# A change to a kernel

A Trainium2 kernel in Tile for eight cores. Each change is traced through the code before it is run; then its result is given, and at the end why.

## The inputs

From the reference program:

~~~python
kernel_name = 'mk_adj_preln_d2_adj_r2_2b9f6e'
~~~

The reference program's inputs, by name, type and shape, before any split over the cores:

~~~text
x: bfloat16 [3327, 256]
adj: bfloat16 [3327, 3327]
L0_gnn_W_sa: bfloat16 [256, 256]
L0_gnn_a_sa: bfloat16 [1, 512]
L0_gnn_W_gcnb: bfloat16 [256, 256]
L0_gnn_b_gcnb: bfloat16 [256]
L0_gnn_Wa: bfloat16 [1, 512]
L0_gnn_ba: bfloat16 [1]
L0_gnn_Wb: bfloat16 [1, 512]
L0_gnn_bb: bfloat16 [1]
L1_gnn_W: bfloat16 [256, 256]
L1_gnn_b: bfloat16 [256]
~~~

## The kernel

This version passes the check below.

~~~python
from concourse import mybir
import concourse.bass as bass
from concourse.masks import make_identity
BF = mybir.dt.bfloat16
F32 = mybir.dt.float32
U16 = mybir.dt.uint16
ALU = mybir.AluOpType
ACT = mybir.ActivationFunctionType
N = 3327
D = 256
R = 416
HX = 262
CH = [(0, 128), (128, 128), (256, 128), (384, 32)]
H1 = 256
W2 = R - H1
EPS = 1e-5
BIG = 32768.0
def input_shard_spec():
    return {}
def kernel(tc, ins, outs):
    with tc.sbuf_pool(name="sb", bufs=1) as sb, tc.psum_pool(name="ps", bufs=1) as ps, tc.manual_schedule():
        def group(name, w):
            return [sb.tile([128, 8, w], BF, name=f"{name}{c}", tag=f"{name}{c}") for c in range(3)] + [
                sb.tile([128, 2, w], BF, name=f"{name}3", tag=f"{name}3")]
        hg, h2g, og = group("hg", HX), group("h2g", D), group("og", D)
        with tc.collective(replica_groups=[list(range(8))], shared_outs=[t[:] for t in hg + h2g + og], sems=12) as cc:
            body(tc, ins, outs, sb, ps, cc, hg, h2g, og)
        out = outs[0]
        sp, act = tc.nc.sync, tc.nc.scalar
        for c in range(3):
            sp.dma_start(out=out[0:7 * R, :].rearrange("(r l) f -> l r f", l=R)[c * 128:(c + 1) * 128],
                         in_=og[c][:, 0:7, :])
            act.dma_start(out=out[2911 + c * 128:2911 + (c + 1) * 128, :], in_=og[c][:, 7, :])
        for r in range(8):
            o = r * R + 384 - (r == 7)
            act.dma_start(out=out[o:o + 32, :].rearrange("(t p) f -> p t f", t=2),
                          in_=og[3][r * 16:(r + 1) * 16, :, :])
def body(tc, ins, outs, sb, ps, cc, hg, h2g, og):
    nc = tc.nc
    x, adj = ins["x"], ins["adj"]
    pe, dve, act, pool, sp = nc.tensor, nc.vector, nc.scalar, nc.gpsimd, nc.sync
    def S(shape, dt, name, tag=None):
        return sb.tile(shape, dt, name=name, tag=tag or name)
    def P(shape, dt, tag, bufs=1):
        return ps.tile(shape, dt, name=f"p_{tag}", tag=tag, bufs=bufs)
    def TR(shape, dt=F32):
        return P(shape, dt, "tr", 3)
    pid = sp.partition_id()
    base = nc.s_assert_within(sp.snap(pid * R - (pid + 1) // 8), 0, N - R,
                               skip_runtime_bounds_check_because="pid is in range(8)")
    rows = S([12, 128], BF, "rows")
    act.dma_start(out=rows[0:4, :], in_=ins["L0_gnn_a_sa"][0, :].rearrange("(q p) -> q p", p=128))
    wsa = S([128, 2, D], BF, "wsa")
    act.dma_start(out=wsa[:], in_=ins["L0_gnn_W_sa"].rearrange("(k p) o -> p k o", p=128))
    act.dma_start(out=rows[4:8, :], in_=ins["L0_gnn_Wa"][0, :].rearrange("(q p) -> q p", p=128))
    act.dma_start(out=rows[8:12, :], in_=ins["L0_gnn_Wb"][0, :].rearrange("(q p) -> q p", p=128))
    dum = S([1, 1], F32, "dum")
    dve.memset(dum[:], 0.0)
    act.activation(dum[:], dum[:], ACT.Exp)
    xo = S([128, 4, D], BF, "xo")
    sp.dma_start(out=xo[:, 0:3, :], in_=x[bass.ds(base, 384), :].rearrange("(c p) f -> p c f", p=128))
    sp.dma_start(out=xo[:32, 3, :], in_=x[bass.ds(base + 384, 32), :])
    A = [S([104, 4, 832], BF, f"A{b}") for b in range(4)]
    pool.memset(A[3][:, :, R:R + 1], 0.0)
    def load_adj(b):
        segs = [(0, 832 * b, 832)] if b < 3 else [(0, 2496, 416), (417, 2912, 415)]
        for o, s, n in segs:
            sp.dma_start(out=A[b][:, :, o:o + n],
                         in_=adj[bass.ds(base, R), s:s + n].rearrange("(c p) f -> p c f", p=104))
    load_adj(0)
    load_adj(1)
    wb = S([128, 2, 258], BF, "wb")
    brow = S([1, 258], BF, "brow")
    w1 = S([128, 2, D], BF, "w1")
    b1bc = S([128, D], BF, "b1bc")
    def late_loads():
        load_adj(2)
        load_adj(3)
        sp.dma_start(out=wb[:, :, 0:D], in_=ins["L0_gnn_W_gcnb"].rearrange("(k p) o -> p k o", p=128))
        sp.dma_start(out=brow[:, 0:D], in_=ins["L0_gnn_b_gcnb"][:].rearrange("(a f) -> a f", a=1))
        sp.dma_start(out=brow[:, D:D + 1], in_=ins["L0_gnn_ba"][:].rearrange("(a f) -> a f", a=1))
        sp.dma_start(out=brow[:, D + 1:D + 2], in_=ins["L0_gnn_bb"][:].rearrange("(a f) -> a f", a=1))
        sp.dma_start(out=w1[:], in_=ins["L1_gnn_W"].rearrange("(k p) o -> p k o", p=128))
        sp.dma_start(out=b1bc[:], in_=ins["L1_gnn_b"][:].partition_broadcast(128))
    ident = S([128, 128], BF, "ident")
    make_identity(nc, ident[:])
    identf = S([128, 128], F32, "identf")
    make_identity(nc, identf[:])
    ones = S([128, 1], BF, "ones")
    pool.memset(ones[:], 1.0)
    onesf = S([128, 1], F32, "onesf")
    pool.memset(onesf[:], 1.0)
    one_row = S([1, 128], BF, "one_row")
    pool.memset(one_row[:], 1.0)
    zrow = S([1, 512], BF, "zrow")
    pool.memset(zrow[:], 0.0)
    mhalf = S([128, 4], F32, "mhalf")
    pool.memset(mhalf[:], -0.5)
    hx = S([128, 4, HX], BF, "hx")
    pool.memset(hx[:, :, D:D + 2], 1.0)
    def zero_bank(t):
        pe.matmul(t, zrow[:, 0:128], zrow[:], start=True, stop=False, skip_group_check=True)
    rt = TR([128, 12], BF)
    pe.transpose(rt[:], rows[:], ident[:12, :12])
    rc = S([128, 12], BF, "rc")
    dve.tensor_copy(rc[:], rt[:])
    wT = S([128, 2, D], BF, "wT")
    wtp = TR([128, 2, D], BF)
    for oc in range(2):
        for k in range(2):
            pe.transpose(wtp[:, oc, k * 128:(k + 1) * 128], wsa[:, k, oc * 128:(oc + 1) * 128], ident[:])
    dve.tensor_copy(wT[:], wtp[:])
    abc = S([128, 4, 128], BF, "abc")
    act.copy(abc[:], rc[:, 0:4].unsqueeze(2).to_broadcast([128, 4, 128]))
    vps = TR([128, 2, D])
    for s in range(2):
        for oc in range(2):
            pe.matmul(vps[:, s, :], abc[:, 2 * s + oc, :], wT[:, oc, :], start=(oc == 0), stop=(oc == 1))
    vbc = S([128, 2, D], F32, "vbc")
    act.copy(vbc[:], vps[:])
    xn = S([128, 4, D], F32, "xn")
    scr = S([128, D], F32, "scr")
    st = S([128, 4, 6], F32, "st")
    mv = S([128, 4, 2], F32, "mv")
    dve.memset(mv[:], 1.0)
    rstd = S([128, 4], F32, "rstd")
    nmr = S([128, 4], F32, "nmr")
    sl = S([128, 4], F32, "sl")
    dve.memset(sl[:], 0.0)
    sr = S([128, 4], F32, "sr")
    ve = S([128, 4], F32, "ve")
    def stats(cs):
        for c in cs:
            n = CH[c][1]
            dve.bn_stats(st[:n, c, :], xo[:n, c, :])
        for c in cs:
            n = CH[c][1]
            dve.bn_aggr(mv[:n, c, :], st[:n, c, :])
        lo, hi = cs[0], cs[-1] + 1
        dve.tensor_scalar(ve[:, lo:hi], mv[:, lo:hi, 1], EPS, None, op0=ALU.add)
        pool.tensor_tensor(rstd[:, lo:hi], ve[:, lo:hi], mhalf[:, lo:hi], op=ALU.pow)
    def shift(lo, hi):
        dve.scalar_tensor_tensor(nmr[:, lo:hi], mv[:, lo:hi, 0], -1.0, rstd[:, lo:hi], op0=ALU.mult, op1=ALU.mult)
    def normed(c, eng):
        n = CH[c][1]
        cs = slice(c, c + 1)
        eng.tensor_scalar(xn[:n, c, :], xo[:n, c, :], rstd[:n, cs], nmr[:n, cs], op0=ALU.mult, op1=ALU.add)
    def relu1(c):
        n = CH[c][1]
        cs = slice(c, c + 1)
        act.activation(hx[:n, c, 0:D], xo[:n, c, :], ACT.Relu, bias=nmr[:n, cs], scale=rstd[:n, cs])
    def right_score(c):
        n = CH[c][1]
        cs = slice(c, c + 1)
        dve.scalar_tensor_tensor(scr[:n, :], xn[:n, c, :], 0.0, vbc[:n, 1, :], op0=ALU.max, op1=ALU.mult,
                                 accum_out=sr[:n, cs])
    def right_score_out(c):
        n = CH[c][1]
        cs = slice(c, c + 1)
        dve.tensor_scalar(hx[:n, c, D + 2:D + 4].bitcast(F32), sr[:n, cs], -0.99, None, op0=ALU.mult)
        act.activation(hx[:n, c, D + 4:D + 6].bitcast(F32), sr[:n, cs], ACT.Exp, scale=-0.01)
    def left_score(c):
        n = CH[c][1]
        dve.scalar_tensor_tensor(scr[:n, :], xn[:n, c, :], 0.0, vbc[:n, 0, :], op0=ALU.max, op1=ALU.mult,
                                 accum_out=sl[:n, c:c + 1])
    def bcast(cc, dst, src, c, sem):
        if c < 3:
            inc = cc.remote_dma_broadcast_einops(dst[c][:].bitcast(U16), src[:, c, :].bitcast(U16), remote_sem=sem,
                                                 repeat="R p f -> S p R f")
        else:
            inc = cc.remote_dma_broadcast_einops(dst[3][:].bitcast(U16).rearrange("p t f -> p (t f)"),
                                                 src[:32, 3, :].bitcast(U16),
                                                 remote_sem=sem, repeat="R (t p) f -> S (R p) (t f)",
                                                 sizes=dict(t=2))
        cc.wait_inc(sem, inc, acquire=[dst[c][:]])
    sems = cc.sems
    wg = S([128, 2, 2], BF, "wg")
    def gate_weights():
        dve.tensor_copy(wb[:, :, D], rc[:, 4:6])
        dve.tensor_copy(wb[:, :, D + 1], rc[:, 8:10])
        dve.tensor_copy(wg[:, :, 0], rc[:, 6:8])
        dve.tensor_copy(wg[:, :, 1], rc[:, 10:12])
    prs = {}
    for b in range(4):
        for c in range(3):
            prs[(b, c)] = [(2 * b, c), (2 * b + 1, c)]
    prs[(None, 3)] = [(0, 3), (1, 3)]
    Ar = S([104, 4, 2, 8, 16], BF, "Ar")
    def gather_rem(b):
        src = A[b][:].rearrange("i c (r l) -> i c r l", l=R)
        for t in range(2):
            lo = 384 + 16 * t
            pool.tensor_copy(Ar[:, :, t, 2 * b:2 * b + 2, :], src[:, :, :, lo:lo + 16])
    adjT, mT = {}, {}
    seq = [(b, c) for b in range(4) for c in range(3)] + [(None, 3)]
    tps = {}
    def transp(p):
        key = seq[p]
        b = key[0]
        tp = TR([128, 2, 512], BF)
        for k, (r, c) in enumerate(prs[key]):
            for ci in range(4):
                if c < 3:
                    off = (r % 2) * R + c * 128
                    src = A[b][:, ci, off:off + 128]
                else:
                    src = Ar[:, ci, r, :, :].rearrange("i r l -> i (r l)")
                pe.transpose(tp[:, k, ci * 104:(ci + 1) * 104], src, ident[:104, :104])
        tps[p] = tp
    def evac(p, eng):
        at = S([128, 2, R], BF, f"adjT{p}")
        if eng is act:
            act.copy(at[:], tps[p][:, :, 0:R])
        else:
            dve.tensor_copy(at[:], tps[p][:, :, 0:R])
        adjT[seq[p]] = at
    def mask(p):
        mt = S([128, 2, R], BF, f"mT{p}")
        dve.tensor_scalar(mt[:], adjT[seq[p]][:], 0.0, -BIG, op0=ALU.is_equal, op1=ALU.mult)
        mT[seq[p]] = mt
    cu = S([128, 4], F32, "cu")
    sln = S([128, R], F32, "sln")
    def left_rows():
        slp = TR([128, R])
        for c, (o, n) in enumerate(CH):
            pe.matmul(slp[:, o:o + n], sl[:n, c:c + 1].to_broadcast([n, 128]), identf[:n, :n], start=True, stop=True)
        act.mul(sln[:], slp[:], -0.99)
        act.activation(cu[:], sl[:], ACT.Exp, scale=0.01)
    hT = S([128, 2, R], BF, "hT")
    def own_hT():
        tp = TR([128, 2, 512], BF)
        for d in range(2):
            for c, (o, n) in enumerate(CH):
                pe.transpose(tp[:, d, o:o + n], hx[:n, c, d * 128:(d + 1) * 128], ident[:n, :n])
        act.copy(hT[:], tp[:, :, 0:R])
    bank = {}
    for t in ("A1", "A2", "E2"):
        bank[t] = P([128, 512], F32, t)
        zero_bank(bank[t][:])
    after_sends = S([32, 1], F32, "after_sends")
    stats([0])
    stats([1, 2, 3])
    transp(0)
    shift(0, 1)
    normed(0, dve)
    relu1(0)
    right_score(0)
    evac(0, act)
    shift(1, 4)
    right_score_out(0)
    normed(1, pool)
    bcast(cc, hg, hx, 0, sems[0])
    relu1(1)
    left_score(0)
    right_score(1)
    normed(2, pool)
    relu1(2)
    right_score_out(1)
    transp(1)
    normed(3, pool)
    bcast(cc, hg, hx, 1, sems[1])
    left_score(1)
    right_score(2)
    relu1(3)
    right_score_out(2)
    bcast(cc, hg, hx, 2, sems[2])
    right_score(3)
    transp(2)
    right_score_out(3)
    bcast(cc, hg, hx, 3, sems[3])
    sp.dma_start(out=after_sends[:], in_=hx[0:32, 3, D + 4:D + 6].bitcast(F32))
    late_loads()
    left_score(2)
    left_score(3)
    evac(1, act)
    transp(3)
    left_rows()
    evac(2, act)
    transp(4)
    evac(3, dve)
    mask(0)
    mask(1)
    mask(2)
    own_hT()
    evac(4, act)
    gather_rem(0)
    gather_rem(1)
    transp(5)
    evac(5, dve)
    mask(3)
    hv = [S([128, 8, 258], BF, f"hv{c}") for c in range(3)] + [S([128, 2, 258], BF, "hv3")]
    A1 = bank["A1"][:].rearrange("p (d n) -> p d n", d=2)
    A2 = bank["A2"][:, 0:2 * W2].rearrange("p (d n) -> p d n", d=2)
    E1 = [P([128, 512], F32, f"E1{c}") for c in range(2)]
    E2 = bank["E2"][:, 0:2 * W2].rearrange("p (d n) -> p d n", d=2)
    T2 = bank["E2"][:, 2 * W2:3 * W2]
    e1, e2 = {}, {}
    ws = {}
    def scores(s, lo, n):
        key = seq[s]
        w = sb.tile([128, 2, n], F32, name="w", tag=f"w{lo}", bufs=2)
        for k, (r, c) in enumerate(prs[key]):
            dve.scalar_tensor_tensor(w[:, k, :], sln[:, lo:lo + n], hg[c][:, r, D + 2:D + 4].bitcast(F32),
                                     mT[key][:, k, lo:lo + n], op0=ALU.add, op1=ALU.min)
        ws[(s, lo)] = w
    def weights(s, lo, n, store):
        e = sb.tile([128, 2, n], BF, name="e", tag=f"e{lo}", bufs=5 if lo == 0 else 9)
        act.activation(e[:], ws[(s, lo)][:], ACT.Exp)
        store[s] = e
    def values(s):
        for r, c in prs[seq[s]]:
            pool.tensor_scalar(hv[c][:, r, :], hg[c][:, r, 0:258], hg[c][:, r, D + 4:D + 6].bitcast(F32), 1.0,
                               op0=ALU.mult, op1=ALU.mult)
    def agg_a(s, dst, lo, n):
        key = seq[s]
        for k, (r, c) in enumerate(prs[key]):
            for d in range(2):
                pe.matmul(dst[:, d, :], hg[c][:, r, d * 128:(d + 1) * 128], adjT[key][:, k, lo:lo + n],
                          start=False, stop=False, skip_group_check=True)
    def agg_e1(s):
        for k, (r, c) in enumerate(prs[seq[s]]):
            for i in range(2):
                pe.matmul(E1[i][:, 0:258], e1[s][:, k, i * 128:(i + 1) * 128], hv[c][:, r, :],
                          start=(s == 0 and k == 0), stop=(s == 12 and k == 1))
    def agg_e2(s):
        for k, (r, c) in enumerate(prs[seq[s]]):
            for d in range(2):
                pe.matmul(E2[:, d, :], hv[c][:, r, d * 128:(d + 1) * 128], e2[s][:, k, :],
                          start=False, stop=False, skip_group_check=True)
    def sum_e2(ss):
        g = 0
        for s in ss:
            for k, (r, c) in enumerate(prs[seq[s]]):
                pe.matmul(T2[32 * g:32 * g + 1, :], hv[c][:, r, D:D + 1], e2[s][:, k, :],
                          start=False, stop=False, skip_group_check=True, tile_position=(0, 32 * g))
                g += 1
    AT = S([128, 2, R], BF, "AT")
    x05 = S([128, 4, D], F32, "x05")
    t1 = S([128, 4, D], F32, "t1")
    g = S([128, 4, 2], F32, "g")
    ET = S([128, 2, R], BF, "ET")
    x1 = S([128, 4, D], F32, "x1")
    y = S([128, 4, D], F32, "y")
    h2 = S([128, 4, D], BF, "h2")
    st2 = S([128, 4, 6], F32, "st2")
    mv2 = S([128, 4, 2], F32, "mv2")
    ve2 = S([128, 4], F32, "ve2")
    rs2 = S([128, 4], F32, "rs2")
    nm2 = S([128, 4], F32, "nm2")
    ca = S([128, 4], F32, "ca")
    gate_weights()
    def gcn_branch(c):
        o, n = CH[c]
        xb = TR([128, 258])
        for d in range(2):
            pe.matmul(xb[:n, :], AT[:, d, o:o + n], wb[:, d, :], start=(d == 0), stop=False, skip_group_check=True)
        pe.matmul(xb[:n, :], one_row[:, :n], brow[:], start=False, stop=False, skip_group_check=True)
        for d in range(2):
            pe.matmul(xb[:n, D:D + 2], hT[:, d, o:o + n], wg[:, d, :], start=False, stop=(d == 1),
                      skip_group_check=True)
        act.activation(g[:n, c, :], xb[:n, D:D + 2], ACT.Tanh, scale=0.5)
        dve.tensor_scalar(g[:n, c, :], g[:n, c, :], 0.5, 0.5, op0=ALU.mult, op1=ALU.add)
        dve.tensor_scalar(t1[:n, c, :], xb[:n, 0:D], g[:n, c, 1:2], None, op0=ALU.mult)
    def gate(c, total):
        n = CH[c][1]
        cs = slice(c, c + 1)
        dve.scalar_tensor_tensor(ca[:n, cs], cu[:n, cs], EPS, total, op0=ALU.mult, op1=ALU.add)
        dve.reciprocal(ca[:n, cs], ca[:n, cs])
        dve.tensor_tensor(ca[:n, cs], g[:n, c, 0:1], ca[:n, cs], op=ALU.mult)
    def attn_branch(c):
        o, n = CH[c]
        cs = slice(c, c + 1)
        xa = TR([128, D])
        for d in range(2):
            pe.matmul(xa[:n, :], ET[:, d, o:o + n], wsa[:, d, :], start=(d == 0), stop=(d == 1))
        dve.scalar_tensor_tensor(y[:n, c, :], xa[:n, :], ca[:n, cs], t1[:n, c, :], op0=ALU.mult, op1=ALU.add)
        act.activation(y[:n, c, :], y[:n, c, :], ACT.Tanh, scale=0.5)
    def norm2(c):
        n = CH[c][1]
        cs = slice(c, c + 1)
        dve.scalar_tensor_tensor(x1[:n, c, :], y[:n, c, :], 0.5, x05[:n, c, :], op0=ALU.mult, op1=ALU.add)
        dve.bn_stats(st2[:n, c, :], x1[:n, c, :])
        dve.bn_aggr(mv2[:n, c, :], st2[:n, c, :])
        dve.tensor_scalar(ve2[:n, cs], mv2[:n, c, 1:2], EPS, None, op0=ALU.add)
        pool.tensor_tensor(rs2[:n, cs], ve2[:n, cs], mhalf[:n, 0:1], op=ALU.pow)
    def norm2_apply(c):
        n = CH[c][1]
        cs = slice(c, c + 1)
        dve.scalar_tensor_tensor(nm2[:n, cs], mv2[:n, c, 0:1], -1.0, rs2[:n, cs], op0=ALU.mult, op1=ALU.mult)
        act.activation(h2[:n, c, :], x1[:n, c, :], ACT.Relu, bias=nm2[:n, cs], scale=rs2[:n, cs])
        bcast(cc, h2g, h2, c, sems[4 + c])
    LAG = 3
    n2, m2 = 0, 0
    def half2_scores():
        nonlocal n2
        if n2 < 13:
            scores(n2, H1, W2)
            n2 += 1
    def half2_weights():
        nonlocal m2
        if m2 < n2:
            weights(m2, H1, W2, e2)
            m2 += 1
    for s in range(13 + LAG):
        p = s + 6
        if p == 10:
            gather_rem(2)
        if p == 12:
            gather_rem(3)
        if s < 13:
            scores(s, 0, H1)
            values(s)
        if p < 13:
            transp(p)
        if s < 13:
            agg_a(s, A1, 0, H1)
        if s >= 1 and s < 14:
            weights(s - 1, 0, H1, e1)
        if p < 13:
            evac(p, dve if p % 2 else act)
        if p - 2 < 13:
            mask(p - 2)
        if s >= 4:
            half2_weights()
            if n2 < 9:
                half2_scores()
        if s == 12:
            act.copy(AT[:, :, 0:H1], A1)
        if s >= LAG:
            agg_e1(s - LAG)
    pool.tensor_scalar(x05[:, 0:2, :], xo[:, 0:2, :], 0.5, 1.0, op0=ALU.add, op1=ALU.mult)
    esb = S([128, 2, D], BF, "esb")
    act.copy(esb[:, 0, :], E1[0][:, 0:D])
    dve.tensor_copy(esb[:, 1, :], E1[1][:, 0:D])
    gcn_branch(0)
    gcn_branch(1)
    for c in range(2):
        gate(c, E1[c][:, D:D + 1])
    def a2e2(s):
        half2_weights()
        half2_scores()
        if s < 13:
            agg_a(s, A2, H1, W2)
        if s >= LAG:
            agg_e2(s - LAG)
            if (s - LAG) % 2 == 1:
                sum_e2([s - LAG - 1, s - LAG])
            elif s - LAG == 12:
                sum_e2([12])
    for s in range(2):
        a2e2(s)
    for c in range(2):
        tp = TR([128, 2, 128], BF)
        for d in range(2):
            pe.transpose(tp[:, d, :], esb[:, c, d * 128:(d + 1) * 128], ident[:])
        if c == 0:
            act.copy(ET[:, :, 0:128], tp[:])
        else:
            dve.tensor_copy(ET[:, :, 128:256], tp[:])
    for s in range(2, 5):
        a2e2(s)
    attn_branch(0)
    attn_branch(1)
    norm2(0)
    norm2(1)
    for s in range(5, 10):
        a2e2(s)
    norm2_apply(0)
    norm2_apply(1)
    pool.tensor_scalar(x05[:, 2:3, :], xo[:, 2:3, :], 0.5, 1.0, op0=ALU.add, op1=ALU.mult)
    pool.tensor_scalar(x05[:32, 3:4, :], xo[:32, 3:4, :], 0.5, 1.0, op0=ALU.add, op1=ALU.mult)
    for s in range(10, 13):
        a2e2(s)
    act.copy(AT[:, :, H1:R], A2)
    for s in range(13, 13 + LAG):
        a2e2(s)
    t2s = S([128, W2], F32, "t2s")
    act.copy(ET[:, :, H1:R], E2)
    dve.tensor_copy(t2s[:], T2)
    gcn_branch(2)
    gcn_branch(3)
    for c in (2, 3):
        o, n = CH[c]
        tcol = TR([128, 1])
        pe.matmul(tcol[:n, :], t2s[:, o - H1:o - H1 + n], onesf[:], start=True, stop=True)
        gate(c, tcol[:n, :])
    attn_branch(2)
    attn_branch(3)
    dp = TR([128, 512])
    zero_bank(dp[:])
    for q in range(0, 13, 2):
        gi = 0
        for s in seq[q:q + 2]:
            for k in range(2):
                pe.matmul(dp[32 * gi:32 * gi + 1, 0:R], ones[:], mT[s][:, k, :], start=False, stop=False,
                          skip_group_check=True, tile_position=(0, 32 * gi))
                gi += 1
    norm2(2)
    norm2(3)
    norm2_apply(2)
    norm2_apply(3)
    degr = S([128, R], F32, "degr")
    act.mul(degr[:], dp[:, 0:R], 1.0 / BIG)
    deg = S([128, 4], F32, "deg")
    dinv = S([128, 4], F32, "dinv")
    deg1 = S([128, 4], F32, "deg1")
    dg = S([128, 4, 128], BF, "dg")
    dcol = TR([128, 4])
    for c, (o, n) in enumerate(CH):
        pe.matmul(dcol[:n, c:c + 1], degr[:, o:o + n], onesf[:], start=True, stop=True)
    for c, (o, n) in enumerate(CH):
        cs = slice(c, c + 1)
        dve.tensor_scalar(deg[:n, cs], dcol[:n, cs], 26.0 * 128.0, 1.0, op0=ALU.add, op1=ALU.max)
        dve.reciprocal(dinv[:n, cs], deg[:n, cs])
        dve.tensor_scalar(deg1[:n, cs], deg[:n, cs], 1.0, None, op0=ALU.add)
        pool.tensor_scalar(dg[:n, c, :n], ident[:n, :n], deg1[:n, cs], 1.0, op0=ALU.mult, op1=ALU.mult)
    CT = S([128, 2, R], BF, "CT")
    ob = S([128, 4, D], BF, "ob")
    z = S([128, 4, D], F32, "z", "xn")
    HALF = [(0, H1), (H1, R)]
    C = [[P([128, 512], F32, t) for t in tt] for tt in (("A1", "E10"), ("E11", "A2"))]
    seq2 = [(b, c) for c in range(3) for b in range(4)] + [(None, 3)]
    def agg2(hf, s, k, start=False, stop=False):
        lo, hi = HALF[hf]
        r, c = prs[seq2[s]][k]
        for d in range(2):
            pe.matmul(C[hf][d][:, 0:hi - lo], h2g[c][:, r, d * 128:(d + 1) * 128], adjT[seq2[s]][:, k, lo:hi],
                      start=start, stop=stop, skip_group_check=True)
    def own2(hf):
        lo, hi = HALF[hf]
        for c in (2 * hf, 2 * hf + 1):
            o, n = CH[c]
            for d in range(2):
                pe.matmul(C[hf][d][:, o - lo:o - lo + n], h2[:n, c, d * 128:(d + 1) * 128], dg[:n, c, :n],
                          start=False, stop=False, skip_group_check=True)
    for s in range(8):
        for k in range(2):
            for hf in range(2):
                agg2(hf, s, k, start=(s == 0 and k == 0))
    own2(0)
    own2(1)
    for hf, (lo, hi) in enumerate(HALF):
        for s in range(8, 13):
            for k in range(2):
                agg2(hf, s, k, stop=(s == 12))
        act.copy(CT[:, 0, lo:hi], C[hf][0][:, 0:hi - lo])
        dve.tensor_copy(CT[:, 1, lo:hi], C[hf][1][:, 0:hi - lo])
        if hf == 0:
            continue
        for c in range(4):
            o, n = CH[c]
            zp = TR([128, D])
            for d in range(2):
                pe.matmul(zp[:n, :], CT[:, d, o:o + n], w1[:, d, :], start=(d == 0), stop=(d == 1))
            dve.scalar_tensor_tensor(z[:n, c, :], zp[:n, :], dinv[:n, c:c + 1], b1bc[:n, :],
                                     op0=ALU.mult, op1=ALU.add)
            dve.scalar_tensor_tensor(ob[:n, c, :], z[:n, c, :], 0.0, x1[:n, c, :], op0=ALU.max, op1=ALU.add)
            bcast(cc, og, ob, c, sems[8 + c])
~~~

## The check

Each version is built for the chip and then run in the instruction-level simulator with its race detector on. The run must end, and the outputs must be finite and agree with the reference within bounds. A version can fail by a data race, a semaphore race, a deadlock, NaN or inf, wrong values, a read of memory that it has not written, or a refusal by the build. The simulator fills memory that was never written with NaN and refuses most reads of bytes that still belong to an earlier tile. Tile gives a tile its slot at its first write; tiles of one tag take their slots in the order in which the code first writes them, while other ready work may be reordered; a deadlock over slots is found when the kernel is built. The race detector takes semaphore waits and drains, with what follows from them, as order. Queue order serves between TensorE's matmuls and transposes, except in the row-tile case below; on another engine it does not order a compute instruction's write after an earlier compute instruction's read, whatever the distance. It also counts as data races, when nothing orders them, two engines on one PSUM bank and 32-partition quadrant, reads included; two matmuls from different row tiles of one tiling mode into one bank and quadrant; and two Pool instructions in which different Q7 cores both read or both write the same 16 partitions, the cores being counted from each operand's start partition. A wait on an engine's compute instruction covers its earlier compute instructions. Most reads of SBUF or PSUM bytes last written under another tensor's name are refused, padding included.

## Change 1, to the kernel above

~~~diff
--- before.py
+++ after.py
@@ -69,12 +69,12 @@
                          in_=adj[bass.ds(base, R), s:s + n].rearrange("(c p) f -> p c f", p=104))
     load_adj(0)
     load_adj(1)
+    load_adj(2)
     wb = S([128, 2, 258], BF, "wb")
     brow = S([1, 258], BF, "brow")
     w1 = S([128, 2, D], BF, "w1")
     b1bc = S([128, D], BF, "b1bc")
     def late_loads():
-        load_adj(2)
         load_adj(3)
         sp.dma_start(out=wb[:, :, 0:D], in_=ins["L0_gnn_W_gcnb"].rearrange("(k p) o -> p k o", p=128))
         sp.dma_start(out=brow[:, 0:D], in_=ins["L0_gnn_b_gcnb"][:].rearrange("(a f) -> a f", a=1))
@@ -130,9 +130,13 @@
     sr = S([128, 4], F32, "sr")
     ve = S([128, 4], F32, "ve")
     def stats(cs):
+        bstats(cs)
+        astats(cs)
+    def bstats(cs):
         for c in cs:
             n = CH[c][1]
             dve.bn_stats(st[:n, c, :], xo[:n, c, :])
+    def astats(cs):
         for c in cs:
             n = CH[c][1]
             dve.bn_aggr(mv[:n, c, :], st[:n, c, :])
@@ -192,7 +196,7 @@
             lo = 384 + 16 * t
             pool.tensor_copy(Ar[:, :, t, 2 * b:2 * b + 2, :], src[:, :, :, lo:lo + 16])
     adjT, mT = {}, {}
-    seq = [(b, c) for b in range(4) for c in range(3)] + [(None, 3)]
+    seq = [(b, c) for c in range(3) for b in range(3)] + [(3, c) for c in range(3)] + [(None, 3)]
     tps = {}
     def transp(p):
         key = seq[p]
@@ -221,14 +225,14 @@
     cu = S([128, 4], F32, "cu")
     sln = S([128, R], F32, "sln")
     def left_rows():
-        slp = TR([128, R])
+        slp = P([128, 512], F32, "E10")
         for c, (o, n) in enumerate(CH):
             pe.matmul(slp[:, o:o + n], sl[:n, c:c + 1].to_broadcast([n, 128]), identf[:n, :n], start=True, stop=True)
-        act.mul(sln[:], slp[:], -0.99)
+        act.mul(sln[:], slp[:, 0:R], -0.99)
         act.activation(cu[:], sl[:], ACT.Exp, scale=0.01)
     hT = S([128, 2, R], BF, "hT")
     def own_hT():
-        tp = TR([128, 2, 512], BF)
+        tp = P([128, 2, 512], BF, "E11")
         for d in range(2):
             for c, (o, n) in enumerate(CH):
                 pe.transpose(tp[:, d, o:o + n], hx[:n, c, d * 128:(d + 1) * 128], ident[:n, :n])
@@ -239,55 +243,63 @@
         zero_bank(bank[t][:])
     after_sends = S([32, 1], F32, "after_sends")
     stats([0])
-    stats([1, 2, 3])
-    transp(0)
+    bstats([1, 2])
     shift(0, 1)
     normed(0, dve)
     relu1(0)
     right_score(0)
-    evac(0, act)
+    right_score_out(0)
+    bstats([3])
+    astats([1, 2, 3])
+    transp(0)
+    transp(3)
+    bcast(cc, hg, hx, 0, sems[0])
     shift(1, 4)
-    right_score_out(0)
     normed(1, pool)
-    bcast(cc, hg, hx, 0, sems[0])
     relu1(1)
     left_score(0)
     right_score(1)
+    right_score_out(1)
     normed(2, pool)
     relu1(2)
-    right_score_out(1)
-    transp(1)
-    normed(3, pool)
     bcast(cc, hg, hx, 1, sems[1])
     left_score(1)
     right_score(2)
+    right_score_out(2)
+    normed(3, pool)
     relu1(3)
-    right_score_out(2)
     bcast(cc, hg, hx, 2, sems[2])
     right_score(3)
-    transp(2)
     right_score_out(3)
     bcast(cc, hg, hx, 3, sems[3])
     sp.dma_start(out=after_sends[:], in_=hx[0:32, 3, D + 4:D + 6].bitcast(F32))
     late_loads()
+    evac(0, act)
+    transp(6)
     left_score(2)
     left_score(3)
+    evac(3, act)
+    transp(1)
+    left_rows()
+    evac(6, dve)
+    mask(0)
     evac(1, act)
-    transp(3)
-    left_rows()
-    evac(2, act)
     transp(4)
-    evac(3, dve)
-    mask(0)
-    mask(1)
-    mask(2)
-    own_hT()
-    evac(4, act)
     gather_rem(0)
     gather_rem(1)
+    own_hT()
+    transp(7)
+    evac(4, dve)
+    mask(1)
+    evac(7, act)
+    transp(2)
+    evac(2, dve)
+    mask(2)
     transp(5)
-    evac(5, dve)
-    mask(3)
+    evac(5, act)
+    transp(8)
+    evac(8, act)
+    gather_rem(2)
     hv = [S([128, 8, 258], BF, f"hv{c}") for c in range(3)] + [S([128, 2, 258], BF, "hv3")]
     A1 = bank["A1"][:].rearrange("p (d n) -> p d n", d=2)
     A2 = bank["A2"][:, 0:2 * W2].rearrange("p (d n) -> p d n", d=2)
@@ -344,6 +356,7 @@
     h2 = S([128, 4, D], BF, "h2")
     st2 = S([128, 4, 6], F32, "st2")
     mv2 = S([128, 4, 2], F32, "mv2")
+    pool.memset(mv2[:], 1.0)
     ve2 = S([128, 4], F32, "ve2")
     rs2 = S([128, 4], F32, "rs2")
     nm2 = S([128, 4], F32, "nm2")
@@ -375,21 +388,25 @@
             pe.matmul(xa[:n, :], ET[:, d, o:o + n], wsa[:, d, :], start=(d == 0), stop=(d == 1))
         dve.scalar_tensor_tensor(y[:n, c, :], xa[:n, :], ca[:n, cs], t1[:n, c, :], op0=ALU.mult, op1=ALU.add)
         act.activation(y[:n, c, :], y[:n, c, :], ACT.Tanh, scale=0.5)
-    def norm2(c):
-        n = CH[c][1]
-        cs = slice(c, c + 1)
-        dve.scalar_tensor_tensor(x1[:n, c, :], y[:n, c, :], 0.5, x05[:n, c, :], op0=ALU.mult, op1=ALU.add)
-        dve.bn_stats(st2[:n, c, :], x1[:n, c, :])
-        dve.bn_aggr(mv2[:n, c, :], st2[:n, c, :])
-        dve.tensor_scalar(ve2[:n, cs], mv2[:n, c, 1:2], EPS, None, op0=ALU.add)
-        pool.tensor_tensor(rs2[:n, cs], ve2[:n, cs], mhalf[:n, 0:1], op=ALU.pow)
-    def norm2_apply(c):
-        n = CH[c][1]
-        cs = slice(c, c + 1)
-        dve.scalar_tensor_tensor(nm2[:n, cs], mv2[:n, c, 0:1], -1.0, rs2[:n, cs], op0=ALU.mult, op1=ALU.mult)
-        act.activation(h2[:n, c, :], x1[:n, c, :], ACT.Relu, bias=nm2[:n, cs], scale=rs2[:n, cs])
-        bcast(cc, h2g, h2, c, sems[4 + c])
-    LAG = 3
+    def norm2(lo, hi):
+        for c in range(lo, hi):
+            n = CH[c][1]
+            dve.scalar_tensor_tensor(x1[:n, c, :], y[:n, c, :], 0.5, x05[:n, c, :], op0=ALU.mult, op1=ALU.add)
+            dve.bn_stats(st2[:n, c, :], x1[:n, c, :])
+        for c in range(lo, hi):
+            n = CH[c][1]
+            dve.bn_aggr(mv2[:n, c, :], st2[:n, c, :])
+        dve.tensor_scalar(ve2[:, lo:hi], mv2[:, lo:hi, 1], EPS, None, op0=ALU.add)
+        pool.tensor_tensor(rs2[:, lo:hi], ve2[:, lo:hi], mhalf[:, lo:hi], op=ALU.pow)
+    def norm2_apply(lo, hi):
+        dve.scalar_tensor_tensor(nm2[:, lo:hi], mv2[:, lo:hi, 0], -1.0, rs2[:, lo:hi], op0=ALU.mult, op1=ALU.mult)
+        for c in range(lo, hi):
+            n = CH[c][1]
+            cs = slice(c, c + 1)
+            act.activation(h2[:n, c, :], x1[:n, c, :], ACT.Relu, bias=nm2[:n, cs], scale=rs2[:n, cs])
+            bcast(cc, h2g, h2, c, sems[4 + c])
+    LAG = 2
+    W2_EARLY = 6
     n2, m2 = 0, 0
     def half2_scores():
         nonlocal n2
@@ -401,54 +418,49 @@
         if m2 < n2:
             weights(m2, H1, W2, e2)
             m2 += 1
-    for s in range(13 + LAG):
-        p = s + 6
-        if p == 10:
-            gather_rem(2)
-        if p == 12:
+    late_t = {4: 9, 5: 10, 6: 11, 8: 12}
+    for s in range(13):
+        scores(s, 0, H1)
+        if s + 3 < 13 and s + 3 < 9 or s >= 7 and s + 2 < 13:
+            mask(s + 3 if s + 3 < 9 else s + 2)
+        if s == 7:
             gather_rem(3)
-        if s < 13:
-            scores(s, 0, H1)
-            values(s)
-        if p < 13:
-            transp(p)
-        if s < 13:
-            agg_a(s, A1, 0, H1)
-        if s >= 1 and s < 14:
+        values(s)
+        if s in late_t:
+            transp(late_t[s])
+        agg_a(s, A1, 0, H1)
+        if s >= 1:
             weights(s - 1, 0, H1, e1)
-        if p < 13:
-            evac(p, dve if p % 2 else act)
-        if p - 2 < 13:
-            mask(p - 2)
-        if s >= 4:
+        if s in late_t:
+            evac(late_t[s], act if s < 8 else dve)
+        if s >= 7:
             half2_weights()
-            if n2 < 9:
+            if n2 < W2_EARLY:
                 half2_scores()
-        if s == 12:
-            act.copy(AT[:, :, 0:H1], A1)
         if s >= LAG:
             agg_e1(s - LAG)
+    weights(12, 0, H1, e1)
+    act.copy(AT[:, :, 0:H1], A1)
+    agg_a(0, A2, H1, W2)
+    agg_a(1, A2, H1, W2)
+    agg_e1(11)
+    agg_a(2, A2, H1, W2)
+    gcn_branch(0)
+    gcn_branch(1)
+    agg_e1(12)
     pool.tensor_scalar(x05[:, 0:2, :], xo[:, 0:2, :], 0.5, 1.0, op0=ALU.add, op1=ALU.mult)
+    def sum_next(s):
+        if s % 2 == 1:
+            sum_e2([s - 1, s])
+        elif s == 12:
+            sum_e2([12])
     esb = S([128, 2, D], BF, "esb")
     act.copy(esb[:, 0, :], E1[0][:, 0:D])
     dve.tensor_copy(esb[:, 1, :], E1[1][:, 0:D])
-    gcn_branch(0)
-    gcn_branch(1)
     for c in range(2):
         gate(c, E1[c][:, D:D + 1])
-    def a2e2(s):
-        half2_weights()
-        half2_scores()
-        if s < 13:
-            agg_a(s, A2, H1, W2)
-        if s >= LAG:
-            agg_e2(s - LAG)
-            if (s - LAG) % 2 == 1:
-                sum_e2([s - LAG - 1, s - LAG])
-            elif s - LAG == 12:
-                sum_e2([12])
-    for s in range(2):
-        a2e2(s)
+    agg_a(3, A2, H1, W2)
+    agg_a(4, A2, H1, W2)
     for c in range(2):
         tp = TR([128, 2, 128], BF)
         for d in range(2):
@@ -457,28 +469,41 @@
             act.copy(ET[:, :, 0:128], tp[:])
         else:
             dve.tensor_copy(ET[:, :, 128:256], tp[:])
-    for s in range(2, 5):
-        a2e2(s)
+    agg_a(5, A2, H1, W2)
+    agg_a(6, A2, H1, W2)
+    half2_scores()
     attn_branch(0)
     attn_branch(1)
-    norm2(0)
-    norm2(1)
-    for s in range(5, 10):
-        a2e2(s)
-    norm2_apply(0)
-    norm2_apply(1)
+    half2_weights()
+    for s in range(0, 3):
+        agg_e2(s)
+        sum_next(s)
+    half2_scores()
+    norm2(0, 2)
+    half2_weights()
+    half2_scores()
+    half2_weights()
+    half2_scores()
+    for s in range(3, 7):
+        agg_e2(s)
+        sum_next(s)
+    norm2_apply(0, 2)
+    for s in range(7, 13):
+        agg_a(s, A2, H1, W2)
+    act.copy(AT[:, :, H1:R], A2)
     pool.tensor_scalar(x05[:, 2:3, :], xo[:, 2:3, :], 0.5, 1.0, op0=ALU.add, op1=ALU.mult)
     pool.tensor_scalar(x05[:32, 3:4, :], xo[:32, 3:4, :], 0.5, 1.0, op0=ALU.add, op1=ALU.mult)
-    for s in range(10, 13):
-        a2e2(s)
-    act.copy(AT[:, :, H1:R], A2)
-    for s in range(13, 13 + LAG):
-        a2e2(s)
+    for s in range(7, 13):
+        half2_weights()
+        half2_scores()
+        agg_e2(s)
+        sum_next(s)
+        if s == 10:
+            gcn_branch(2)
+            gcn_branch(3)
     t2s = S([128, W2], F32, "t2s")
     act.copy(ET[:, :, H1:R], E2)
     dve.tensor_copy(t2s[:], T2)
-    gcn_branch(2)
-    gcn_branch(3)
     for c in (2, 3):
         o, n = CH[c]
         tcol = TR([128, 1])
@@ -495,10 +520,8 @@
                 pe.matmul(dp[32 * gi:32 * gi + 1, 0:R], ones[:], mT[s][:, k, :], start=False, stop=False,
                           skip_group_check=True, tile_position=(0, 32 * gi))
                 gi += 1
-    norm2(2)
-    norm2(3)
-    norm2_apply(2)
-    norm2_apply(3)
+    norm2(2, 4)
+    norm2_apply(2, 4)
     degr = S([128, R], F32, "degr")
     act.mul(degr[:], dp[:, 0:R], 1.0 / BIG)
     deg = S([128, 4], F32, "deg")
~~~

### Trace

1. The hunks, in order:
- `load_adj(2)` moves out of `late_loads` to sit after `load_adj(1)` on SP; it writes A[2].
- `stats` splits into `bstats` and `astats` (st, mv, ve, rstd).
- `seq` becomes c-major for b 0..2, then (3,0),(3,1),(3,2),(None,3).
- `slp` moves from tag `tr` to `E10`, as [128,512]; own_hT's `tp` moves to `E11`.
- The prologue is reordered: sends on sems[0..3], transp, evac and mask for 0..8, and gather_rem(0..2).
- `pool.memset(mv2[:], 1.0)` is added; `norm2` and `norm2_apply` take ranges.
- LAG goes from 3 to 2 and W2_EARLY = 6 appears; the main loop, second-half schedule and tail are rewritten (w0/w256, e0/e256, A1, A2, E1, E2, TR).

2. Loads. A[2] takes segment (0, 1664, 832), and `bass.ds(base, R)` has the same bound as before. SP now issues it before the sends, and it depends on nothing later. A[3] remains in late_loads, with column R written by `pool.memset`. The segments 0..415 and 417..831 complete it.

3. Statistics. `stats([0])` fills st, mv, ve and rstd for column 0. `bstats([1,2])` and `bstats([3])` precede `astats([1,2,3])`, so every bn_aggr has its st. `ve[:,1:4]` reads mv for chunk 3 on partitions 32..127; `dve.memset(mv[:], 1.0)` wrote those. `shift(1, 4)` follows astats and precedes normed(1). bstats is a local resolved at call time, after its definition. This closes.

4. Is each send complete? Chunk 0: relu1(0) writes columns 0..255, the Pool memset 256..257, and right_score_out(0) 258..261, all before bcast 0. Chunk 1: normed, relu1, right_score and right_score_out precede bcast 1. Chunks 2 and 3 have the same four before their bcasts. left_score 0..3 all precede left_rows, and each reads an xn already written. None of these sends reads data that arrives from another core, so the new order adds no circle of waits between the cores here. The instructions that the helper's library call emits are not printed, but its calls and semaphores keep their pairing.

5. New PSUM tags. Banks: tr 3 + A1 + A2 + E2 + E10 + E11 = 8, exactly all of PSUM, as before. `slp` is one 2 KiB bank. Its four matmuls write columns 0..415, and the read was cut to `slp[:, 0:R]`. Each `start=True` clears bits but not data, and the column ranges are disjoint, so earlier results survive. `tp` under E11 is 2*512*2 = 2048 bytes; it writes 0..415 of each half and reads the same.
Could E1 see the old tensors' data or bits? `start=(s == 0 and k == 0)` overwrites columns 0..257 on all 128 partitions, and only those columns are read. The first matmul takes the slot only after act.mul and act.copy release it, both written earlier. This closes.

6. seq indices: 0=(0,0), 1=(1,0), 2=(2,0), 3=(0,1), 4=(1,1), 5=(2,1), 6=(0,2), 7=(1,2), 8=(2,2), 9..11=(3,0..2), 12=(None,3). transp order is 0,3,6,1,4,7,2,5,8; in the loop 9 at s=4, 10 at s=5, 11 at s=6, 12 at s=8.
TR slots (3): rt, wtp and vps are evacuated before these. 0 and 3 are live; evac(0) comes before transp(6); evac(3) before transp(1); evac(6) and evac(1) before transp(4); transp(7), then evac(4), evac(7), then transp(2). There are never more than three unevacuated tiles, and every evacuation needed for a slot is issued before the transpose needing it. In the loop each transp has its evac in the same trip. No cycle.

7. Masks. The condition parses as `(s+3<13 and s+3<9) or (s>=7 and s+2<13)`. s=0..5 give mask 3..8; s=6 gives none; s=7..10 give 9..12; s=11 and 12 give none. Masks 0, 1, 2 are in the prologue. All thirteen exist once. mask(9) at s=7 follows evac(9) at s=4; mask(12) at s=10 follows evac(12) at s=8. scores(9) and scores(12) come later. gather_rem(3) at s=7 precedes transp(12) at s=8, and gather_rem(2) is in the prologue, so all of Ar is written.

8. First-half pipeline. scores(s) needs w0 two slots: weights(s-2) was issued at trip s-1. e0 has five slots: weights(s-1), then agg_e1(s-2), so about two are live. agg_e1 runs 0..10 at s=2..12, then 11 and 12 after the loop; weights(12) is issued first. start falls at 0 and stop at s=12, k=1. A1 has all thirteen agg_a before `act.copy(AT[:, :, 0:H1], A1)`.

9. Second-half pipeline. s=7: scores 0. s=8: weights 0, scores 1. By s=12: weights 4, scores 5 (n2=6, m2=5). Then scores 6, with w live 5 and 6; weights 5; agg_e2 0..2; scores 7; weights 6; scores 8; weights 7; scores 9; agg_e2 3..6. At the end of that w 8 and 9 are live. Last loop: s=7 weights 8, scores 10; s=8 weights 9, scores 11; s=9 weights 10, scores 12; s=10 weights 11; s=11 weights 12. Each scores(n) comes after weights(n-2). Each agg_e2(s) has e2[s]. Sum pairs [0,1], [2,3], ..., [10,11], then [12], all once; at most eight e256 tiles precede any release, and there are nine slots.

10. A2 calls: 0,1; 2; 3,4; 5,6; 7..12, thirteen in all, before `act.copy(AT[:, :, H1:R], A2)`. gcn_branch(2) and (3) at s=10 come after that copy. gcn_branch(0) and (1) follow the first AT copy and precede gate, which reads g. Their xb tiles come from TR after evac(12); the ET transposes find a slot freed by earlier DVE work.

11. A possible bank conflict: gate now follows the esb copies directly, so DVE may read `E1[0][:, D:D+1]` while `act.copy(esb[:, 0, :], E1[0][:, 0:D])` runs on the same bank. Previously gcn_branch's Tanh dependency stood between them. The Trainium skill counts even two reads of one bank and quadrant as a collision, so an order is needed. Both go through one tensor, E1[0]; Tile's bank tracking serialises any same-bank pair of two engines within a tensor. The tail pair `act.copy(ET[:, :, H1:R], E2)` and `dve.tensor_copy(t2s[:], T2)` rests on the same mechanism. Closed by that rule.

12. norm2 ranges. `ve2[:, 2:4]` reads mv2 on partitions 32..127 of column 3, which bn_aggr does not write; `pool.memset(mv2[:], 1.0)` does, earlier. nm2 reads mv2 column 0 likewise and rs2 just written in full. Operands are [128,2] throughout. x05[:,0:2] precedes norm2(0,2), and x05 chunks 2 and 3 precede norm2(2,4). All Pool operands start at partition 0, so the same cores serve the same partitions.

13. Tail. The degree sum runs over all thirteen mT whatever their order, with four groups per pair, so counts and the constant 26*128 still match. C takes A1, E10, E11 and A2 after their last readers. seq2 is indexed by key and unaffected by the new seq.

14. Nothing found fails. The riskiest new access is the read of E1[0] by gate beside the ACT copy, closed by same-tensor bank serialisation; next are the full-partition mv2 reads, closed by the memset. The forecast is a pass.

Verdict before the run: it passes the check (chance of passing: 89 in 100).

### Result

The version passed the check.

## Why change 1 passed

A near version deadlocked:

~~~text
concourse.bass_interp.DeadlockException: Deadlock detected!
Tile w_817 (needed by I-818, InstTensorScalarPtr from kernel.py::315) is waiting for a slot of tag 'w256' of pool 'sb' (bufs=2); all of that tag's slots are held by w_801, w_814.
If the tiles on a line above must be live at the same time, raise bufs= for their tag or give some of them another tag.
Core 0, ins I-819, InstTensorScalarPtr from kernel.py::315 deadlocked waiting for instruction I-818, InstTensorScalarPtr from kernel.py::315 to start in instruction I-819
[cut]
~~~

From that version to this one:

~~~diff
--- before.py
+++ after.py
@@ -483,4 +483,5 @@
     half2_weights()
     half2_scores()
+    half2_weights()
     half2_scores()
     for s in range(3, 7):
~~~

The tight place is tag `w256`: `scores` takes one of two slots per call, and a slot is freed only when `weights` has read it. The rule, from the message and the code, is that `scores(n)` can run only after `weights(n-2)`, so nothing that `weights(n-2)` has to wait for may stand behind `scores(n)`.

The main loop ends with n2 = 6 and m2 = 5. After it, in code order: scores 6, weights 5, scores 7, weights 6, scores 8, weights 7, scores 9. No more than two w tiles are ever live, and the last loop begins with weights 8.

The near version lacks the added `half2_weights()` between the last two `half2_scores()`. There scores 7 and 8 hold both slots when scores 9 asks for a third. Weights 7 would come only in the later loop, at its first `half2_weights()`, after scores 9 in the code.

The message fits: `w_817` waits for tag `w256` (bufs=2), held by `w_801` and `w_814`, and in code order the first call to ask for a third slot is scores 9, so step 9 waits while steps 7 and 8 hold. I-819, likely the same step's k = 1 write, waits for I-818. The build found this, so no program reached a chip.

The trace in hindsight. The forecast was right. Step 9 decided it: it counted n2=6, m2=5 after the loop and put "weights 7" between "scores 8" and "scores 9", exactly the call whose absence deadlocked the near version. Step 1's list slips, giving the prologue the masks for 0..8 where it holds masks 0..2, as step 7 says. Recounted, at most six e256 tiles are live, inside its bound of eight against nine slots. The pass settles for the simulator step 11's doubt about `gate` reading E1[0] beside `act.copy(esb[:, 0, :], E1[0][:, 0:D])`, which rested on same-tensor bank ordering rather than on printed waits, and step 12's reads of mv2 on partitions that `bn_aggr` does not write, covered by the memset. Step 4 left open the unprinted instructions that the broadcast helper's library call emits.

To carry over. When hand-scheduled producer and consumer calls of a tag with two slots are regrouped, list them in code order with their counters and check that each new tile's first write comes after the last read of the tile two before it.
